# A change to a kernel

A Trainium2 kernel in raw Bass. Each change is traced through the code before it is run; then its result is given, and at the end why.

## The inputs

From the reference program:

~~~python
kernel_name = 'mk_decoder_preln_d1_seqx_r4_b5a06d'
~~~

The reference program's inputs, by name, type and shape:

~~~text
x: float32 [8, 256, 512]
ctx_1024: float32 [8, 256, 256]
fside_BxSx2_0: float32 [8, 256, 2]
L0_attn_wqkv: float32 [1536, 512]
L0_attn_wg: float32 [512, 512]
L0_attn_wo: float32 [512, 512]
L0_attn_gn_weight: float32 [8]
L0_attn_gn_bias: float32 [8]
L0_xattn_Wq: float32 [512, 512]
L0_xattn_Wkv: float32 [256, 1024]
L0_xattn_Wout: float32 [512, 512]
L0_xattn_bout: float32 [512]
L0_ffn_gate_w: float32 [8, 512]
L0_ffn_expert_fc1: float32 [8, 352, 512]
L0_ffn_expert_fc2: float32 [8, 352, 512]
L0_ffn_expert_proj: float32 [8, 512, 352]
L0_ffn_shared_fc1: float32 [1408, 512]
L0_ffn_shared_fc2: float32 [1408, 512]
L0_ffn_shared_proj: float32 [512, 1408]
L0_ffn_shared_gate_w: float32 [1, 512]
~~~

## The kernel

This version passes the check below. Parts that the changes do not touch are left out, as marked.

~~~python
from contextlib import ExitStack
import concourse.bass as bass
import numpy as np
from concourse import mybir
FP32 = mybir.dt.float32
FP32R = mybir.dt.float32r
FP16 = mybir.dt.float16
BF16 = mybir.dt.bfloat16
I32 = mybir.dt.int32
ALU = mybir.AluOpType
ACT = mybir.ActivationFunctionType
AX = mybir.AxisListType
P = 128
B, S, C = 8, 256, 512
NT = B * S // P
TB = S // P
KT = C // P
EPS = 1e-5
RH, RD, ROT = 8, 64, 32
XH, XD, CTXW = 32, 16, 256
# ... lines 21 to 25 left out
def matmul3(nc, out, left, right, start, stop):
    (lh, ll), (rh, rl) = left, right
    nc.tensor.matmul(out, ll, rh, start=start, stop=False)
    nc.tensor.matmul(out, lh, rl, start=False, stop=False)
    return nc.tensor.matmul(out, lh, rh, start=False, stop=stop)
# ... lines 31 to 37 left out
class First:
    def __init__(self, nc):
        def sb(stack, name, shape, dt=FP32):
            return stack.enter_context(nc.sbuf_tensor("a_first_" + name, shape, dt))
        with ExitStack() as view:
            self.xh, self.xl = (sb(view, k, [P, KT, S], FP32R) for k in ("xh", "xl"))
# ... lines 44 to 52 left out
    def load_chunk(self, sp, packs, pack_dram, g, f):
        for e in range(2):
            at = slice(f % 2 * 8 + e, f % 2 * 8 + 8, 2)
# ... lines 56 to 58 left out
def retention(nc, X, slots, first, packs, table, x_dram, wa_dram, decay_dram, rot_dram, gn_dram, blk_dram, ident, ident_dram,
# ... lines 60 to 62 left out
    with ExitStack() as mem:
# ... lines 64 to 90 left out
        with ExitStack() as view:
            view.enter_context(nc.sbuf_tensor("a_q_under_lo", [P, 4, 2, S], FP32))
            qset.append(view.enter_context(nc.sbuf_tensor("a_q_lo", [P, 2, 2, S], FP32R)))
        ac0, hi0, bs0, lo0 = zip(first.kset, qset)
        xh, xl = sb("xh", [P, KT, S], FP32R), sb("xl", [P, KT, S], FP32R)
# ... lines 96 to 110 left out
        def pb(name, shape):
            return mem.enter_context(nc.psum_tensor("a_" + name, shape, FP32))
# ... lines 113 to 115 left out
        rt = pb("rt", [P, KT, S])
# ... lines 117 to 122 left out
        tile_var, tile_rstd, tile_xn, tile_tx, tile_xh, tile_xl = (
            sem("tile_" + k) for k in ("var", "rstd", "xn", "tx", "xh", "xl"))
# ... lines 125 to 131 left out
        xl_done = sem("xl_done")
# ... lines 133 to 144 left out
        def part(n):
            return (0, slice(n * 2 * C, (n + 1) * 2 * C)) if n < 2 else (n - 1, slice(0, KT * C))
# ... lines 147 to 203 left out
        def _(pe):
# ... lines 205 to 212 left out
            def gemm_chunk(b, c, first, ks=range(KT)):
                if 0 in ks and (not first or c >= 2):
# ... lines 215 to 217 left out
                    else:
                        pe.wait_ge(gemm_act, b * 8 + (c - 1 if c >= 2 else 0))
                        pe.wait_ge(rot_done, b * 4 + (min(c - 1, 4) if c >= 2 else 0))
                        if c < 2 and not (isinstance(b, int) and b == 1):
# ... lines 222 to 226 left out
                if c >= 6:
                    for m in range(2 * (c - 6), 2 * (c - 5)):
                        for k in range(KT):
                            o = k * C + m * P
                            last = matmul3(nc, bank[:, m % 2 * S:(m % 2 + 1) * S], (wh[w][:, o:o + P], wl[w][:, o:o + P]),
                                           (xh[:, k, :], xl[:, k, :]), k == 0, k == KT - 1)
                    last.then_inc(gemm_done, 1)
                    return
                for k in ks:
# ... lines 236 to 238 left out
                    last = matmul3(nc, bank, (xh[:, k, t * P:(t + 1) * P], xl[:, k, t * P:(t + 1) * P]),
# ... lines 240 to 242 left out
            def scores(b, p, first=False):
# ... lines 244 to 249 left out
                for e in range(2):
                    r = slice(e * RD, (e + 1) * RD)
                    nc.tensor.matmul(sc[:, e, 0:S], kT[r, p, 0:P], qT[r, p, :], start=True, stop=True)
                for e in range(2):
                    r = slice(e * RD, (e + 1) * RD)
                    last = nc.tensor.matmul(sc[:, e, S:384], kT[r, p, P:S], qT[r, p, P:S], start=True, stop=True)
                last.then_inc(sc_done, 1)
            def ret(b, p):
# ... lines 258 to 260 left out
                for j, at, cols in ((0, slice(0, S), slice(0, S)), (1, slice(P, S), slice(S, 384))):
                    for e in range(2):
                        h = 2 * p + e
                        last = nc.tensor.matmul(rt[e * RD:(e + 1) * RD, p, at], vraw[:, j, h * RD:(h + 1) * RD],
                                                sd[:, p % 2, e, cols], start=j == 0, stop=j == 1)
                last.then_inc(ret_done, 1)
            def transpose_q(b):
                pe.wait_ge(rot_added, b * 4 + 2)
                pe.wait_ge(gemm_act, b * 8 + 2)
                pe.wait_ge(xl_done, b + 1)
# ... lines 271 to 304 left out
            def turn_table(g):
                if g == 0:
                    pe.wait_ge(csr_done, 1)
                    pe.wait_ge(xl_done, B + 1)
# ... lines 309 to 325 left out
            def first_q(n):
# ... lines 327 to 329 left out
                for r in range(2):
                    for m in range(KT):
                        o = m * C + (2 * r + n) * P
                        last = matmul3(nc, gemm[:, n, r * S:(r + 1) * S], (qwh[:, o:o + P], qwl[:, o:o + P]),
                                       (first.xh[:, m, :], first.xl[:, m, :]), m == 0, m == KT - 1)
                last.then_inc(kq_mm, 1)
            def body(b, lead):
                if lead:
                    output(b - 1)
                for p in range(KT):
                    if p == 0:
                        pe.wait_ge(xl_done, b + 2)
# ... lines 342 to 378 left out
            def first_turn(t):
                for k in range(KT):
                    last = nc.tensor.transpose((tp, rt)[t][:, k, t * P:(t + 1) * P], xn[:, t, k * P:(k + 1) * P], ident[:, :])
# ... lines 382 to 388 left out
            for c in range(8):
                if c == 1:
                    pe.wait_ge(xl_done, 1)
# ... lines 392 to 407 left out
        def _(dve):
            def tile_at(b, t):
                return X[:, t, :] if isinstance(b, int) and b == B else X[:, b * TB + t, :]
# ... lines 411 to 427 left out
            def x_low(b, high=xh, low=xl):
                dve.wait_ge(xh_done, b + 1)
                nc.vector.tensor_tensor(low[:, :, :], tp[:, :, :], as_f32(high[:, :, :]), ALU.subtract).then_inc(xl_done, 1)
# ... lines 431 to 479 left out
            def group_stats(b, p, m):
                dve.wait_ge(ret_done, b * 4 + p + 3)
                return nc.vector.bn_stats(out=gst[:, m, :], in_=rt[:, m, :])
# ... lines 483 to 520 left out
            def body(b, lead, base):
                own = Chain(dve, dve_own, 0 if isinstance(b, int) else OWN, b, base)
# ... lines 523 to 556 left out
                if isinstance(b, int) and b == B - 2:
# ... lines 558 to 560 left out
            def last_body(b, base):
                own = Chain(dve, dve_own, 0, b, base)
                x_low(B, first.xh, first.xl)
# ... lines 564 to 588 left out
                halves = (slice(0, 2), slice(2, 4))
# ... lines 590 to 608 left out
            def first_low_x(t, high, done):
                dve.wait_ge(high, 1)
                at = slice(t * P, (t + 1) * P)
                nc.vector.tensor_tensor(xl[:, :, at], (tp, rt)[t][:, :, at], as_f32(xh[:, :, at]), ALU.subtract).then_inc(done, 1)
# ... lines 613 to 639 left out
            first_low_x(1, xh_done, xl_done)
# ... lines 641 to 661 left out
        def _(act):
            def chunk_out(c, gb):
                act.wait_ge(gemm_done, gb * 8 + c + 1)
                bank = gemm[:, c % 2, :]
                if c < 4:
                    src = bank.rearrange("p (h d) -> p h d", h=RH)[:, :, ROT:RD]
                    dst = qk[:, c // 2, c % 2, :].rearrange("p (h d) -> p h d", h=RH)[:, :, ROT:RD]
                    nc.scalar.copy(dst, src).then_inc(gemm_act, 1)
                elif c < 6:
                    nc.scalar.copy(vraw[:, c - 4, :], bank).then_inc(gemm_act, 1)
                else:
                    g = 2 * (c - 6)
                    nc.scalar.copy(graw[:, g:g + 2, :].rearrange("p m s -> p (m s)"), bank).then_inc(gemm_act, 1)
            def q_out(b):
                act.wait_ge(tq_done, b + 1)
                nc.scalar.copy(qT[:, :, :], tp[:, :, :]).then_inc(q_done, 1)
            def k_out(b):
                act.wait_ge(tk_done, b + 1)
                nc.scalar.copy(kT[:, :, :], tp[:, :, :]).then_inc(k_done, 1)
            def next_high(n):
                act.wait_ge(next_in[n], 16)
                nc.scalar.copy(slots[1 - n], raw[:, n, :]).then_inc(next_done, 1)
            def normed(b):
                act.wait_ge(coef_done, b + 1)
                for m in range(KT):
                    last = nc.scalar.activation(y[:, m, :], rt[:, m, :], ACT.Identity, bias=gb[:, m:m + 1], scale=ga[:, m:m + 1])
                last.then_inc(y_done, 1)
            def first_high(which, n):
                act.wait_ge(summed0, 2 * which + n + 1)
                nc.scalar.copy(hi0[which][:, :, n, :], ac0[which][:, :, n, :]).then_inc(rh0_done, 1)
            def body(b):
                act.wait_ge(tx_done, b + 2)
                nc.scalar.copy(xh[:, :, :], tp[:, :, :]).then_inc(xh_done, 1)
# ... lines 695 to 700 left out
                if isinstance(b, int) and b == B - 2:
# ... lines 702 to 705 left out
                if isinstance(b, int) and b == B - 2:
# ... lines 707 to 711 left out
                for m in (slice(0, 2), slice(2, 4)):
                    nc.scalar.copy(zh[:, m, :], z[:, m, :]).then_inc(zh_done, 1)
                chunk_out(7, b + 1)
            def last_body(b):
                act.wait_ge(tx_done, B + 1)
                nc.scalar.copy(first.xh[:, :, :], tp[:, :, :]).then_inc(xh_done, 1)
                act.wait_ge(ctx0_in, 16)
                nc.scalar.copy(first.ch[:, :, :], first.craw[:, :, :]).then_inc(ch0_done, 1)
# ... lines 720 to 727 left out
                def table_out(a, z):
                    for g in range(a, z):
                        act.wait_ge(tab_mm, g + 1)
                        nc.scalar.copy(table[:, :, g * S:(g + 1) * S], tp[:, g % 2 * 2:g % 2 * 2 + 2, :]).then_inc(tab_read, 1)
# ... lines 732 to 739 left out
                for half, m in enumerate((slice(0, 2), slice(2, 4))):
                    act.wait_ge(z_done, b + 1 + half)
                    nc.scalar.copy(zh[:, m, :], z[:, m, :]).then_inc(zh_done, 1)
# ... lines 743 to 745 left out
            def high_piece(n):
                c, cols = part(n)
                act.wait_ge(raw_in[n], 16)
                nc.scalar.copy(wh[c][:, cols], raw[:, c % 2, cols]).then_inc(wh_done, 1)
            def first_high_x(t, turned, done):
                act.wait_ge(turned, 1)
                at = slice(t * P, (t + 1) * P)
                nc.scalar.copy(xh[:, :, at], (tp, rt)[t][:, :, at]).then_inc(done, 1)
# ... lines 754 to 776 left out
        def _(pool):
# ... lines 778 to 801 left out
            def body(b):
# ... lines 803 to 810 left out
                for half, m in enumerate((slice(0, 2), slice(2, 4))):
# ... lines 812 to 844 left out
def cross_attention(nc, X, Wa, Wb, first, csT, wb_dram, ctx_dram, bout_dram, pack_dram, ident, held, final, lead, ws_dram, gate_dram, const_dram, tri_dram):
    VW = 32
    HP = XH // 2
    with ExitStack() as mem:
# ... lines 849 to 854 left out
        xh = sb("xh", [P, KT, S], FP32R)
        xn = sb("xn", [P, TB, C])
        ch, cl = sb("ch", [P, CKT, S], FP32R), sb("cl", [P, CKT, S], FP32R)
        xl = sb("xl", [P, KT, S], FP32R)
# ... lines 859 to 863 left out
        ah, al = xh, xl
# ... lines 865 to 881 left out
        def pb(name, shape):
            return mem.enter_context(nc.psum_tensor("b_" + name, shape, FP32))
        rt = pb("rt", [P, 4, 512])
# ... lines 885 to 896 left out
        summed, rh_done, rl_done = sem("summed"), sem("rh_done"), sem("rl_done")
        v_read, bias_added = sem("v_read"), sem("bias_added")
        row_mm, mx_done, nm_done = sem("row_mm"), sem("mx_done"), sem("nm_done")
# ... lines 900 to 916 left out
        def uses(g, what, n):
# ... lines 918 to 920 left out
            for m, use in enumerate(ORDER):
                if m % 2 == place % 2:
                    more, done = ahead - use[0] // T + (m <= place), int(use[1] in AHEAD)
                    if isinstance(g, int):
# ... lines 925 to 927 left out
            return total if isinstance(g, int) else g * per + total
        def due(i, live, step):
            return [d for d in live if i - d * T == step]
        def pairs(i, live, lag):
            return [(d, i - d * T - lag) for d in live if 0 <= i - d * T - lag < HP]
        def quads(i, live, lag):
            return [(d, (i - d * T - lag) // 2) for d in live if 0 <= i - d * T - lag < HP and (i - d * T - lag) % 2 == 0]
# ... lines 935 to 946 left out
        def fresh(g):
            return isinstance(g, int) and g <= 0
        def second(g):
            return isinstance(g, int) and g == 1
        @block.sync
        def _(sp):
# ... lines 953 to 955 left out
            def rotated_out(g, n):
                which, c = n // 2, n % 2
                for split, done, out, terms in ((hi, rh_done, hi_out, ((0, 2), (0, 1))[which]), (lo, rl_done, lo_out, ((1,), (2,))[which])):
# ... lines 959 to 963 left out
            def chunk(g, f):
# ... lines 965 to 976 left out
                if not fresh(g):
                    sp.wait_ge(st_mm, (g - 1) * HP + (4 * f + 4))
# ... lines 979 to 993 left out
            def body(b, live):
                for i in range(T):
                    if isinstance(b, int) and b == B - 1 and i == 1:
                        lead_loads()
                    if isinstance(b, int) and b == 0 and i == 3:
# ... lines 999 to 1002 left out
                    for d in due(i, live, -14):
                        if not (isinstance(b, int) and (b + d + 1 >= B or b + d == 0)):
# ... lines 1005 to 1017 left out
        def _(pe):
            def rows(g, p):
                if p % 4 == 0:
                    pe.wait_ge(chunk_in[p // 4], g * 64 + 64)
                pe.wait_ge(mx_done, g * HP + (p + 1))
                for t in range(TB):
                    for e in range(2):
                        r = slice(64 * e, 64 * e + 3 * XD + 2)
                        last = nc.tensor.matmul(rt[:, e, t * S:(t + 1) * S], qT[r, p, t * P:(t + 1) * P], kT[r, p, :], start=True, stop=True)
                last.then_inc(row_mm, 1)
            def logits(g, p):
# ... lines 1029 to 1031 left out
                pe.wait_ge(e_done, g * HP + (p + 1))
                for j in range(TB):
                    for e in range(2):
                        r = slice(64 * e, 64 * e + 3 * XD + 2)
                        last = nc.tensor.matmul(rt[:, 2 + e, j * S:(j + 1) * S], kT[r, p, j * P:(j + 1) * P], qT[r, p, :], start=True, stop=True)
                last.then_inc(st_mm, 1)
            def values(g, q):
# ... lines 1039 to 1042 left out
                pe.wait_ge(e_done, g * HP + (2 * q + 3))
# ... lines 1044 to 1060 left out
            def use(g, what, n, parts):
                bank = BANK[what, n]
                out = gm[:, bank, :]
                a = slice(n % 2 * P, (n % 2 + 1) * P)
                if 0 in parts:
                    earlier = uses(g, what, n) - 1
                    if not (isinstance(earlier, int) and earlier == 0):
# ... lines 1068 to 1073 left out
                elif what == "k":
                    if 0 in parts:
                        pe.wait_ge(cl_done, g)
                    for r in parts:
# ... lines 1078 to 1081 left out
                elif what == "q":
                    if n == 0 and 0 in parts:
                        for t in range(TB):
                            pe.wait_ge(gm_read[BANK["x", t]], uses(g, "x", t))
                    for part in parts:
                        r = part // 2
                        for m in range(part % 2 * 2, part % 2 * 2 + 2):
                            o = m * C + (2 * r + n) * P
                            last = matmul3(nc, out[:, r * S:(r + 1) * S], (wh[:, 0, o:o + P], wl[:, 0, o:o + P]),
                                           (xh[:, m, :], xl[:, m, :]), m == 0, m == KT - 1)
                elif what == "v":
                    high, low = (first.ch, first.cl) if fresh(g) else (ch, cl)
                    for m in parts:
                        o = (2 * m + 1) * C
                        last = matmul3(nc, out, (high[:, m, a], low[:, m, a]), (wh[:, 1, o:o + C], wl[:, 1, o:o + C]),
                                       m == 0, m == CKT - 1)
                elif what == "o":
                    if n == 0:
                        pe.wait_ge(attn_done, g * 8 + 9)
                    for m in range(KT):
                        last = nc.tensor.transpose(out[:, m * P:(m + 1) * P], attn[:, n, m * P:(m + 1) * P], ident[:, :])
                else:
                    if 0 in parts:
                        pe.wait_ge(wl_done, 1)
                        pe.wait_ge(gm_read[BANK["o", n]], uses(g, "o", n))
                    for m in parts:
                        last = matmul3(nc, out, (ah[:, m, a], al[:, m, a]), (wh[:, 2, m * C:(m + 1) * C], wl[:, 2, m * C:(m + 1) * C]),
                                       m == 0, m == KT - 1)
                if PARTS[what] - 1 in parts:
                    last.then_inc(gm_mm[bank], 1)
            def lead_turn(t):
                pe.wait_ge(lead.xn_done, t + 1)
                if t < 2:
                    for n in range(2):
                        pe.wait_ge(gm_read[BANK["w", n]], uses(B - 2, "w", n))
                else:
                    pe.wait_ge(lead.xl_done, t - 1)
# ... lines 1119 to 1124 stand in the diff
                        for n in range(2):
                            use(0, "v", n, (0, 1))
                    for d, p in pairs(i, live, 0):
                        rows(b + d, p)
                    for d, p in pairs(i, live, LAGS):
                        logits(b + d, p)
                    for d, q in quads(i, live, LAGV + 1):
                        turn_values(b + d, q)
                    for k in range(4):
                        for d in due(i, live, 4 * k + 4):
                            turn_maxima(b + d, k)
                        for d in due(i, live, 4 * k + 5):
                            pe.wait_ge(mt_done, (b + d) * 4 + (k + 1))
# ... lines 1138 to 1151 stand in the diff
                nc.vector.bn_stats(out=st[:, 0, :], in_=X[:, g * TB, :])
            def statistics(g, own):
                own.step(nc.vector.bn_stats(out=st[:, 1, :], in_=X[:, g * TB + 1, :]))
                nc.vector.tensor_copy(spare[:, :], st[:, 0, 0:1])
                for t in range(TB):
                    last = nc.vector.bn_aggr(out=mv[:, t, :], in_=st[:, t, :])
                own.step(last)
                nc.vector.tensor_scalar(var[:, :], mv[:, :, 1], EPS, None, ALU.add).then_inc(var_done, 1)
            def normalize(g, t):
                if t == 0:
                    dve.wait_ge(rstd_done, g)
                last = nc.vector.tensor_scalar(xn[:, t, :], X[:, g * TB + t, :], mv[:, t, 0:1], rstd[:, t:t + 1], ALU.subtract, ALU.mult)
                if t == TB - 1:
                    last.then_inc(xn_done, 1)
            def take(g, what, n):
                bank = BANK[what, n]
                src = gm[:, bank, :]
                a = slice(n % 2 * P, (n % 2 + 1) * P)
                if what in ("x", "o"):
                    high, low, done, ahead = (xh, xl, xh_done, 1) if what == "x" else (ah, al, ah_done, 0)
                    dve.wait_ge(done, g * 2 + (n + 1 - 2 * ahead))
                    nc.vector.tensor_tensor(low[:, :, a], src.rearrange("p (m s) -> p m s", s=P), as_f32(high[:, :, a]), ALU.subtract)\
                        .then_inc(gm_read[bank], 1)
                elif what in ("k", "q"):
                    dve.wait_ge(gm_mm[bank], uses(g, what, n))
                    if not (second(g) and what == "k"):
# ... lines 1178 to 1187 left out
            def maximum(g, p):
                dve.wait_ge(row_mm, g * HP + (p + 1))
                nc.vector.tensor_reduce(out=mx[:, :, 2 * p:2 * p + 2].rearrange("p t e -> p e t"),
                                        in_=rt[:, 0:2, :].rearrange("p e (t s) -> p e t s", s=S), op=ALU.max, axis=AX.X).then_inc(mx_done, 1)
            def negate(g, k, own):
                dve.wait_ge(mx_done, g * HP + (4 * k + 5))
# ... lines 1194 to 1225 left out
            def body(b, live):
                if isinstance(b, int):
# ... lines 1228 to 1230 left out
                for i in range(T):
                    if isinstance(b, int) and b == 0 and i == 10:
                        low_weights()
                    if isinstance(b, int) and b == B:
# ... lines 1235 to 1259 left out
                    if not (isinstance(b, int) and b > B):
# ... lines 1261 to 1264 left out
                if isinstance(b, int):
# ... lines 1266 to 1274 left out
            def lead_low(t):
                dve.wait_ge(lead.xh_done, t + 1)
                at = slice(t * P, (t + 1) * P)
                nc.vector.tensor_tensor(lead.xl[0][:, :, at], gm[:, t % 2, :].rearrange("p (m s) -> p m s", s=P),
                                        as_f32(lead.xh[0][:, :, at]), ALU.subtract).then_inc(lead.xl_done, 1)
# ... lines 1280 to 1282 left out
            dve.sem_inc(mx_done, 1)
            bodies(dve, body)
        @block.scalar
        def _(act):
            def take(g, what, n):
                bank = BANK[what, n]
                src = gm[:, bank, :]
                a = slice(n % 2 * P, (n % 2 + 1) * P)
                if what in ("x", "o", "v"):
                    act.wait_ge(gm_mm[bank], uses(g, what, n))
                if what == "x":
                    if n == 0 and not (isinstance(g, int) and g < 3):
# ... lines 1295 to 1298 left out
                    nc.scalar.copy(xh[:, :, a], src.rearrange("p (m s) -> p m s", s=P)).then_inc(xh_done, 1)
                elif what == "o":
                    if n == 0 and not (isinstance(g, int) and g + 2 >= B):
                        for c in range(2):
                            act.wait_ge(gm_mm[BANK["q", c]], uses(g + 2, "q", c))
                    nc.scalar.copy(ah[:, :, a], src.rearrange("p (m s) -> p m s", s=P)).then_inc(ah_done, 1)
                elif what == "v":
                    if not fresh(g):
                        act.wait_ge(v_read, g)
                    nc.scalar.copy(vn[:, n, :], src).then_inc(gm_read[bank], 1)
            def high_context(g):
                act.wait_ge(ctx_in, g * 16)
                landed = first.craw if second(g) else craw
                nc.scalar.copy(ch[:, :, :], landed[:, :, :]).then_inc(ch_done, 1)
            def high_rows(g, n):
# ... lines 1314 to 1316 left out
                nc.scalar.copy(hi[:, :, n % 2, :], ac[:, :, n % 2, :]).then_inc(rh_done, 1)
            def maxima_out(g, k):
# ... lines 1319 to 1321 left out
                nc.scalar.copy(mT[:, k % 2, :], av[0:32, S:2 * S]).then_inc(mt_done, 1)
            def values_out(g, q):
                act.wait_ge(av_done, g * 8 + (q + 3))
                nc.scalar.copy(at[:, q % 2, :], av[:, 0:S]).then_inc(at_done, 1)
            def exponentials(g, p):
                act.wait_ge(st_mm, g * HP + (p + 1))
# ... lines 1328 to 1330 left out
                nc.scalar.activation(pf[:, s:s + 2, :], rt[:, 2:4, :], ACT.Exp, scale=XD ** -0.5, bias=zero[:, :]).then_inc(e_done, 1)
# ... lines 1332 to 1336 left out
            def lead_high(t):
                act.wait_ge(lead.tx_done, t + 1)
                nc.scalar.copy(lead.xh[0][:, :, t * P:(t + 1) * P], gm[:, t % 2, :].rearrange("p (m s) -> p m s", s=P))\
                    .then_inc(lead.xh_done, 1)
            def body(b, live):
                for i in range(T):
                    if isinstance(b, int) and b == 0:
                        if i == 9:
                            act.wait_ge(raw_in, 16)
                            nc.scalar.copy(wh[:, 2, :], raw[:, :]).then_inc(wh_done, 1)
# ... lines 1347 to 1349 left out
                    if isinstance(b, int) and b == B:
# ... lines 1351 to 1354 left out
                        if i == 0:
                            act.wait_ge(lead.const_in, 48)
                            nc.scalar.copy(lead.gwh[:, :, :], lead.graw[:, :, :]).then_inc(lead.gwh_done, 1)
# ... lines 1358 to 1378 left out
        def _(pool):
# ... lines 1380 to 1396 left out
            def low_rows(g, n):
                pool.wait_ge(rh_done, g * 4 + (n - 3))
                c = n % 2
                nc.gpsimd.tensor_tensor(lo[:, :, c, :], ac[:, :, c, :], as_f32(hi[:, :, c, :]), ALU.subtract).then_inc(rl_done, 1)
# ... lines 1401 to 1415 left out
            def lead_split(k):
# ... lines 1417 to 1420 left out
                nc.gpsimd.tensor_tensor(w_k[:, 1, :], raw_k[:, 1, :], as_f32(w_k[:, 0, :]), ALU.subtract).then_inc(lead.w_done, 1)
            def body(b, live):
                for i in range(T):
                    if isinstance(b, int) and b == B and i == 0:
# ... lines 1425 to 1427 left out
                        nc.gpsimd.tensor_tensor(lead.gwl[:, :, :], lead.graw[:, :, :], as_f32(lead.gwh[:, :, :]), ALU.subtract)\
                            .then_inc(lead.gwl_done, 1)
                        lead_split(1)
                    if isinstance(b, int) and b == 0 and i == 6:
# ... lines 1432 to 1441 left out
                    if not (isinstance(b, int) and b > B):
# ... lines 1443 to 1462 left out
            bodies(pool, body)
class Lead:
    def __init__(self, nc):
        def sb(stack, name, shape, dt=FP32):
            return stack.enter_context(nc.sbuf_tensor("c_" + name, shape, dt))
        with ExitStack() as view:
            self.w = [sb(view, "w%d" % k, [P, 2, 3 * C], FP32R) for k in range(2)]
            self.graw = sb(view, "graw", [P, KT, P])
            self.gwh, self.gwl = (sb(view, k, [P, KT, P], FP32R) for k in ("gwh", "gwl"))
            self.const, self.tri = sb(view, "const", [P, 8 + 64 + 40 + 40]), sb(view, "tri", [P, P])
            self.shift_by = sb(view, "shift_by", [P, NT])
        with ExitStack() as view:
            self.wraw = [sb(view, "wraw%d" % k, [P, 2, 3 * C]) for k in range(2)]
        with ExitStack() as view:
            sb(view, "under_keep", [P, 2, 6 * C])
            self.keep = sb(view, "keep", [P, 4, C])
        with ExitStack() as view:
            sb(view, "under_keep_low", [P, 2, 6 * C])
            self.keep_low = sb(view, "keep_low", [P, 4, C], FP32R)
        with ExitStack() as view:
            sb(view, "first", [P, NT, C])
            groups = {}
            for name in ("xh1", "xh0", "xl0", "xh2", "xh3", "xl1", "xl2", "xl3"):
                groups[name] = sb(view, name, [P, KT, C], FP32R)
            sb(view, "gap", [P, KT * P * 2])
            for g in range(NT // 4):
                groups["xn%d" % g] = sb(view, "xn%d" % g, [P, 4, C])
            self.xh, self.xl, self.xn = ([groups["%s%d" % (k, g)] for g in range(NT // 4)] for k in ("xh", "xl", "xn"))
        self.raw_in = [nc.alloc_semaphore("c_raw_in%d" % k) for k in range(3)]
        (self.const_in, self.high_done, self.w_done, self.gwh_done, self.gwl_done, self.shift_done, self.xn_done,
         self.tx_done, self.xh_done, self.xl_done) = (
            nc.alloc_semaphore("c_" + k) for k in ("const_in", "high_done", "w_done", "gwh_done", "gwl_done", "shift_done", "xn_done",
                                                   "tx_done", "xh_done", "xl_done"))
def feed_forward(nc, X, final, row_tables, lead, ws_dram, we_dram, ident, out_dram):
    G = NT // 4
    HID = FS // P
    STEPS = HID * G
    LAG = 2
    HELD = 3
    NOW = STEPS - HELD * G
    FIXED = 5
    UP = 2 * KT * FE
    PJ = 3 * C
    EW = UP + PJ
    PW = 3 * C
    RING = 3
    MAGIC = 1.5 * 2.0 ** 23
    POOLED = 3
    rows_in, rows_out = row_tables
    with ExitStack() as mem:
        def sb(name, shape, dt=FP32, stack=mem):
            return stack.enter_context(nc.sbuf_tensor("c_" + name, shape, dt))
        def pb(name, shape, stack=mem):
            return stack.enter_context(nc.psum_tensor("c_" + name, shape, FP32))
        def sem(name):
            return nc.alloc_semaphore("c_" + name)
        sb("first_place", [P, NT, C])
        shift_by, const, tri, keep, keep_low = lead.shift_by, lead.const, lead.tri, lead.keep, lead.keep_low
        xn, xh, xl, gwh, gwl = lead.xn, lead.xh, lead.xl, lead.gwh, lead.gwl
# ... lines 1522 to 1540 left out
        with ExitStack() as view:
            lg = sb("lg", [P, C], FP32, view)
# ... lines 1543 to 1561 left out
        fc = pb("fc", [P, 2, 2, C])
        with ExitStack() as view:
            tp, rl = pb("tp", [P, 2, C], view), pb("rl", [P, C], view)
# ... lines 1565 to 1567 left out
        with ExitStack() as view:
            rt = pb("rt", [P, 4, P], view)
# ... lines 1570 to 1572 left out
        raw_in, high_done, w_done, gwl_done = lead.raw_in, lead.high_done, lead.w_done, lead.gwl_done
# ... lines 1574 to 1577 left out
        tx_done, xh_done, xl_done = lead.tx_done, lead.xh_done, lead.xl_done
        rl_done, lg_done, rt_done, L_done = sem("rl_done"), sem("lg_done"), sem("rt_done"), sem("L_done")
        shifted, exp_done, mask_done, rank_done, rows_done, plan_done = (
            sem(k) for k in ("shifted", "exp_done", "mask_done", "rank_done", "rows_done", "plan_done"))
        fc_done, s_done, hf_done, hh_done, hl_done = (sem(k) for k in ("fc_done", "s_done", "hf_done", "hh_done", "hl_done"))
# ... lines 1583 to 1591 left out
        landed0, landed1 = [sem("landed0%d" % k) for k in range(3)], [sem("landed1%d" % g) for g in range(G)]
# ... lines 1593 to 1596 left out
        def held_raw(n):
            g, f = (n - NOW) % G, n // G
            return keep[:, g, :] if f == HID - 3 else wraw[(f + 2) % 3][:, g // 2, g % 2 * C:(g % 2 + 1) * C]
        def held_low(n):
            g, f = (n - NOW) % G, n // G
# ... lines 1602 to 1605 left out
        def pair(p):
            return NOW + p % HELD * G + p // HELD
        def sum_at(g, k):
            return fc[:, k // 2, k % 2, :] if g % 2 == 0 else (yp[:, k, :] if k < 3 else ex[:, :])
        def rows_at(n):
            return xe[:, n % 2, :]
        def tile_of(idx):
            return 4 * (idx // 4 % G) + idx % 4
# ... lines 1614 to 1639 left out
        def _(pool):
            def split(f):
# ... lines 1642 to 1645 left out
                nc.gpsimd.tensor_tensor(w[k][:, 1, :], wraw[k][:, 1, :], as_f32(w[k][:, 0, :]), ALU.subtract).then_inc(w_done, 1)
# ... lines 1647 to 1653 left out
            def expert(e):
                k = (e + 2) % RING
                pool.wait_ge(ew_in[e % RING], 16 * (e // RING + 1))
                for part, (lo, hi) in enumerate(((0, UP), (UP, EW))):
                    high = ring[:, k * 2 * EW + lo:k * 2 * EW + hi]
                    low = ring[:, k * 2 * EW + EW + lo:k * 2 * EW + EW + hi]
                    raw = eraw[:, k, EW + lo:EW + hi]
                    nc.gpsimd.tensor_tensor(high, raw, zero[:, :].to_broadcast([P, hi - lo]), ALU.add).then_inc(high_done, 1)
                    pool.wait_ge(high_done, HID + 2 * e + part + 1)
                    nc.gpsimd.tensor_tensor(low, raw, as_f32(high), ALU.subtract).then_inc(ew_done, 1)
            def gather(t, k, into):
                nc.gpsimd.indirect_dma_start(
                    out=into[:, t, :], out_offset=None, in_=rows_out,
                    in_offset=bass.IndirectOffsetOnAxis(ap=rows[:, k, t:t + 1], axis=0)).then_inc(landed1[t // 4] if k else landed0[t % 3], 16)
            nc.gpsimd.memset(zero[:, :], 0.0).then_inc(presets, 1)
            nc.gpsimd.memset(ones[:, :], 1.0).then_inc(presets, 1)
            nc.gpsimd.memset(mask[:, :, :], 0.0).then_inc(presets, 1)
            nc.gpsimd.memset(power[:, :], -0.5).then_inc(presets, 1)
            pool.wait_ge(presets, 4)
            pool.sem_inc(d_done, 1)
            pool.wait_ge(var_done, 1)
            nc.gpsimd.tensor_tensor(rstd[:, NT - TB:NT], var[:, NT - TB:NT], power[:, :].to_broadcast([P, TB]), ALU.pow).then_inc(rstd_done, 1)
            split(2)
            pool.wait_ge(rows_done, 1)
            for f in range(3, 7):
                split(f)
# ... lines 1680 to 1686 stand in the diff
            expert(0)
            pool.wait_ge(fc_done, STEPS)
            fetch(1)
            fetch(2)
            expert(1)
            expert(2)
            pool.wait_ge(plan_done, 1)
            for e in range(RING, E):
                done = pool.value_load(plan[0:1, e - RING:e - RING + 1], min_val=1, max_val=SLOTS)
                pool.wait_ge(d_done, done + 1)
                pool.sem_inc(freed, 1)
                fetch(e)
                if e == RING:
                    for p in range(FIXED):
                        pool.wait_ge(ph_done, p + 1)
                        nc.gpsimd.tensor_tensor(held_low(pair(p)), held_raw(pair(p)), as_f32(held_high(p)), ALU.subtract).then_inc(pool_low, 1)
                expert(e)
            done = pool.value_load(plan[0:1, E - 2:E - 1], min_val=1, max_val=SLOTS)
            pool.wait_ge(ye_done, done + 2)
            pool.sem_inc(freed, 1)
            for t in range(NT):
                if t >= 3:
                    pool.wait_ge(landed0[t % 3], 16 * (t // 3))
                gather(t, 0, early)
            for t in range(POOLED):
                pool.wait_ge(landed0[t % 3], 16 * (t // 3 + 1))
# ... lines 1713 to 1719 left out
        def _(dve):
# ... lines 1721 to 1726 left out
            def low_x(a, b):
                for t in range(a, b):
                    dve.wait_ge(xh_done, t + 1)
                    at = slice(t % 4 * P, (t % 4 + 1) * P)
                    nc.vector.tensor_tensor(xl[t // 4][:, :, at], tp[:, t % 2, :].rearrange("p (m s) -> p m s", s=P),
                                            as_f32(xh[t // 4][:, :, at]),
                                            ALU.subtract).then_inc(xl_done, 1)
            def router_logits(g):
                dve.wait_ge(rt_done, g + 1)
                nc.vector.tensor_copy(L[:, 4 * g:4 * g + 4, :], rt[:, :, 0:16]).then_inc(L_done, 1)
            def shift():
                dve.wait_ge(L_done, G)
# ... lines 1739 to 1800 left out
            def hidden(n):
                dve.wait_ge(s_done, n + 1)
                into = s[:, n % 2, :] if n < NOW else held_raw(n)
                nc.vector.tensor_tensor(into, s[:, n % 2, :], fc[:, n % 2, 1, :], ALU.mult).then_inc(hf_done, 1)
# ... lines 1805 to 1815 left out
            def gated(n):
                dve.wait_ge(se_done, n + 1)
                dve.wait_ge(u2_done, n + 1)
                nc.vector.tensor_tensor(se[:, n % 2, 0:FE], se[:, n % 2, 0:FE], fc[:, n % 2, 1, 0:FE], ALU.mult).then_inc(he_done, 1)
# ... lines 1820 to 1901 left out
            def late_sums(g):
                for t in range(4 * g, 4 * g + 4):
                    dve.wait_ge(landed1[g], 64)
                    if g < G - 1:
# ... lines 1906 to 1908 left out
                    nc.vector.scalar_tensor_tensor(out=X[:, t, :], in0=late[:, t, :], scalar=gain[:, 1, t:t + 1],
                                                   in1=X[:, t, :], op0=ALU.mult, op1=ALU.add).then_inc(finished if g < G - 1 else joined, 1)
            def held_sums(g):
                for k in range(4):
                    t = 4 * g + k
                    dve.wait_ge(dm_done, t + 1)
                    if g < G - 1:
# ... lines 1916 to 1918 left out
                    nc.vector.scalar_tensor_tensor(out=X[:, t, :], in0=sum_at(g, k), scalar=shared[:, t:t + 1],
                                                   in1=X[:, t, :], op0=ALU.mult, op1=ALU.add).then_inc(dadded if g < G - 1 else finished, 1)
            early_sums(POOLED, 9)
            pair_low(5)
            early_sums(9, 12)
            pair_low(6)
            held_sums(0)
            pair_low(7)
            early_sums(12, 16)
            pair_low(8)
            late_sums(0)
            held_sums(1)
            pair_low(9)
            pair_low(10)
            late_sums(1)
            pair_low(11)
            held_sums(2)
            late_sums(2)
            late_sums(3)
            held_sums(3)
        @block.scalar
        def _(act):
            def normalize(a, b):
                if b == NT:
                    act.wait_ge(shift_done, 3)
                for t in range(a, b):
                    nc.scalar.activation(xn[t // 4][:, t % 4, :], X[:, t, :], ACT.Identity, scale=rstd[:, t:t + 1],
                                         bias=shift_by[:, t:t + 1]).then_inc(xn_done, 1)
            def high_x(a, b):
                for t in range(a, b):
# ... lines 1949 to 1958 stand in the diff
                    act.wait_ge(hf_done, n - 1)
                elif n >= 2:
                    act.wait_ge(hl_done, n - 1)
                nc.scalar.activation(s[:, n % 2, :], fc[:, n % 2, 0, :], ACT.Silu).then_inc(s_done, 1)
            def high(n):
                act.wait_ge(hf_done, n + 1)
                if n >= 3:
                    act.wait_ge(ymm_done, 4 * (n - 2))
                nc.scalar.copy(hh[:, n % 3, :], s[:, n % 2, :]).then_inc(hh_done, 1)
            def high_xT(n):
                act.wait_ge(te_done, n + 1)
                if n >= 2:
                    act.wait_ge(u2_done, n - 1)
                nc.scalar.copy(xTh[:, n % 2, :], ex[:, :]).then_inc(xTh_done, 1)
            def expert_silu(n):
                act.wait_ge(u1_done, n + 1)
                if n >= 2:
                    act.wait_ge(th_done, n - 1)
                nc.scalar.activation(se[:, n % 2, 0:FE], fc[:, n % 2, 0, 0:FE], ACT.Silu).then_inc(se_done, 1)
            def high_hT(n):
                act.wait_ge(th_done, n + 1)
                if n >= 2:
                    act.wait_ge(d_done, n)
                nc.scalar.copy(hTh[:, n % 2, :], eh[:, 0:384]).then_inc(hTh_done, 1)
            def product_out(n):
                act.wait_ge(d_done, n + 2)
                if n >= 2:
                    act.wait_ge(ye_out[n % 2], 16 * (n // 2))
                nc.scalar.copy(ye[:, n % 2, :], ey[:, n % 2, :]).then_inc(ye_done, 1)
            act.wait_ge(shift_done, 2)
            normalize(4, 6)
            logits_out(0)
# ... lines 1991 to 2006 left out
            def pair_high(p):
# ... lines 2008 to 2015 left out
                nc.scalar.copy(held_high(p), held_raw(pair(p))).then_inc(ph_done, 1)
# ... lines 2017 to 2021 left out
            high_xT(1)
            act.wait_ge(hf_done, STEPS)
            expert_silu(0)
            for n in range(SLOTS):
                high_hT(n)
                if n + 1 < SLOTS:
                    expert_silu(n + 1)
                if n + 2 < SLOTS:
                    high_xT(n + 2)
                product_out(n)
                if 2 <= n < 2 + FIXED:
                    pair_high(n - 2)
            for k in range(2):
                act.wait_ge(ye_out[k], 16 * ((SLOTS + 1 - k) // 2))
            act.sem_inc(ye_done, 2)
            for p in range(FIXED, HELD * G):
                pair_high(p)
        @block.tensor
        def _(pe):
            def transpose_x(a, b):
                for t in range(a, b):
                    pe.wait_ge(xn_done, t + 1)
                    if t >= 6:
                        pe.wait_ge(xl_done, t - 1)
                    for m in range(KT):
# ... lines 2047 to 2056 stand in the diff
                last.then_inc(rl_done, 1)
            def transpose_logits(g):
                pe.wait_ge(lg_done, g + 1)
                if g:
                    pe.wait_ge(L_done, g)
                for k in range(4):
                    last = nc.tensor.transpose(rt[:, k, :], lg[:, k * P:(k + 1) * P], ident[:, :])
                last.then_inc(rt_done, 1)
            def up(n, halves=(0, 1)):
                f, g = n // G, n % G
                if 0 in halves:
                    if g == 0:
                        pe.wait_ge(w_done, f + 1)
                    if f == 0:
                        pe.wait_ge(xl_done, 4 * g + 4)
                    if n >= 2:
                        pe.wait_ge(hf_done, n - 1)
                for half in halves:
                    for m in range(KT):
                        o = slice(half * C + m * P, half * C + (m + 1) * P)
                        last = matmul3(nc, fc[:, n % 2, half, :], (w[f % 3][:, 0, o], w[f % 3][:, 1, o]),
                                       (xh[g][:, m, :], xl[g][:, m, :]), m == 0, m == KT - 1)
                if 1 in halves:
                    last.then_inc(fc_done, 1)
            def down(n):
                f = n // G
                pe.wait_ge(hl_done, n + 1)
                for k in range(4):
                    if n * 4 + k >= 3:
                        pe.wait_ge(added, n * 4 + k - 2)
                    a = slice(k * P, (k + 1) * P)
                    matmul3(nc, yp[:, (n * 4 + k) % 3, :], (hh[:, n % 3, a], hl[:, n % 3, a]),
                            (w[f % 3][:, 0, 2 * C:PW], w[f % 3][:, 1, 2 * C:PW]), True, True).then_inc(ymm_done, 1)
            def held_down(g):
# ... lines 2091 to 2096 left out
                for j in range(HELD):
# ... lines 2098 to 2103 left out
                    for k in range(4):
                        a = slice(k * P, (k + 1) * P)
# ... lines 2106 to 2111 left out
            def count_ranks():
# ... lines 2113 to 2115 left out
                pe.wait_ge(L_done, G)
# ... lines 2117 to 2127 left out
            def expert_up(n, half):
# ... lines 2129 to 2136 left out
                at = ((owner + 2) % RING) * (2 * EW)
                for m in range(KT):
                    o = (half * KT + m) * FE
                    a = slice(m * P, (m + 1) * P)
                    last = matmul3(nc, fc[:, n % 2, half, 0:FE], (xTh[:, n % 2, a], xTl[:, n % 2, a]),
                                   (ring[:, bass.ds(at + o, FE)], ring[:, bass.ds(at + (EW + o), FE)]), m == 0, m == KT - 1)
                last.then_inc((u1_done, u2_done)[half], 1)
            def transpose_hidden(n):
                pe.wait_ge(he_done, n + 1)
                if n:
                    pe.wait_ge(hTl_done, n)
                else:
                    pe.wait_ge(added, 4 * NOW)
                for j in range(3):
                    last = nc.tensor.transpose(eh[:, j * P:(j + 1) * P], se[:, n % 2, j * P:(j + 1) * P], ident[:, :])
                last.then_inc(th_done, 1)
            def expert_down(n):
                owner = owners[n]
                pe.wait_ge(hTl_done, n + 1)
                pe.wait_ge(ew_done, owner * 2 + 2)
                if n >= 2:
                    pe.wait_ge(ye_done, n - 1)
                at = ((owner + 2) % RING) * (2 * EW)
                for j in range(3):
                    o = UP + j * C
                    a = slice(j * P, (j + 1) * P)
# ... lines 2163 to 2172 stand in the diff
                router(n + 1)
                if n < 2:
                    transpose_x(8 + 4 * n, 10 + 4 * n)
            up(3, (0,))
            transpose_logits(3)
            up(3, (1,))
            down(0)
            down(1)
            for n in range(LAG + 2, STEPS):
                up(n)
                if n - LAG < NOW:
                    down(n - LAG)
                if n == 7:
                    count_ranks()
            pe.wait_ge(plan_done, 1)
            words = [pe.value_load(plan[0:1, E + k:E + k + 1], min_val=0, max_val=8 ** 8 - 1) for k in range(5)]
            owners = [(words[n // 8] // 8 ** (n % 8)) % 8 for n in range(SLOTS)]
            transpose_rows(0)
            transpose_rows(1)
            expert_up(0, 0)
            expert_up(0, 1)
            for n in range(SLOTS):
                if n + 1 < SLOTS:
                    expert_up(n + 1, 0)
                transpose_hidden(n)
                if n + 1 < SLOTS:
# ... lines 2199 to 2202 left out
            for g in range(G):
# ... lines 2204 to 2230 left out
def layout_feed_forward(i):
# ... lines 2232 to 2237 left out
    for e in range(E):
        pj = np.zeros((3 * P, C), np.float32)
        pj[:FE] = i["L0_ffn_expert_proj"][e].T
        parts = [across(i[k][e]) for k in ("L0_ffn_expert_fc1", "L0_ffn_expert_fc2")] + [tiles(pj)]
        experts.append(np.concatenate([a.reshape(P, -1) for a in parts], 1))
# ... lines 2243 to 2266 left out
        lead = Lead(nc)
# ... lines 2268 to 2294 left out
~~~

## The check

Each version is built for the chip and then run in the instruction-level simulator with its race detector on. The run must end, and the outputs must be finite and agree with the reference within bounds. A version can fail by a data race, a semaphore race, a deadlock, NaN or inf, wrong values, a read of memory that it has not written, or a refusal by the build. The simulator fills memory that was never written with NaN and refuses most reads of bytes that still belong to an earlier tile. The race detector takes semaphore waits and drains, with what follows from them, as order. Queue order serves between TensorE's matmuls and transposes, except in the row-tile case below; on another engine it does not order a compute instruction's write after an earlier compute instruction's read, whatever the distance. It also counts as data races, when nothing orders them, two engines on one PSUM bank and 32-partition quadrant, reads included; two matmuls from different row tiles of one tiling mode into one bank and quadrant; and two Pool instructions in which different Q7 cores both read or both write the same 16 partitions, the cores being counted from each operand's start partition. A wait on an engine's compute instruction covers its earlier compute instructions. Most reads of SBUF or PSUM bytes last written under another tensor's name are refused, padding included.

## Change 1, to the kernel above

~~~diff
--- before.py
+++ after.py
@@ -1119,6 +1119,20 @@
                 for m in range(KT):
                     last = nc.tensor.transpose(gm[:, t % 2, m * P:(m + 1) * P], lead.xn[0][:, t, m * P:(m + 1) * P], ident[:, :])
                 last.then_inc(lead.tx_done, 1)
+            def lead_router(parts):
+                if 0 in parts:
+                    pe.wait_ge(mx_done, B * HP + 1)
+                    pe.wait_ge(lead.gwl_done, 1)
+                    pe.wait_ge(lead.xl_done, 4)
+                for m in parts:
+                    matmul3(nc, rt[:, 1, :], (lead.gwh[:, m, :], lead.gwl[:, m, :]), (lead.xh[0][:, m, :], lead.xl[0][:, m, :]),
+                            m == 0, m == KT - 1)
+            def lead_up():
+                pe.wait_ge(lead.w_done, 1)
+                for m in range(KT):
+                    o = slice(m * P, (m + 1) * P)
+                    matmul3(nc, rt[:, 0, :], (lead.w[0][:, 0, o], lead.w[0][:, 1, o]), (lead.xh[0][:, m, :], lead.xl[0][:, m, :]),
+                            m == 0, m == KT - 1)
             def body(b, live):
                 for i in range(T):
                     if isinstance(b, int) and b == 0 and i == 0:
@@ -1138,14 +1152,17 @@
                     if isinstance(b, int) and b == B and 4 <= i < 8:
                         lead_turn(i - 4)
                     if isinstance(b, int) and b == B and i == 10:
-                        pe.wait_ge(lead.xl_done, 4)
+                        lead_router((0, 1))
                     for d, q in quads(i, live, LAGV):
                         values(b + d, q)
                     for step, what, n, parts in PLAN:
                         for d in due(i, live, step):
                             if not (fresh(b + d) and step < 0):
                                 use(b + d, what, n, parts)
+                    if isinstance(b, int) and b == B and i == 11:
+                        lead_router((2, 3))
             bodies(pe, body)
+            lead_up()
         @block.vector
         def _(dve):
             def bn_first(g):
@@ -1680,7 +1697,7 @@
                 for t in range(4 * (f - 3), 4 * (f - 2)):
                     scatter(t)
             pool.wait_ge(scattered, 16 * 2 * NT)
-            pool.wait_ge(rl_done, G)
+            pool.wait_ge(rl_done, G - 1)
             fetch(0)
             for f in range(7, HID):
                 split(f)
@@ -1949,10 +1966,11 @@
                     act.wait_ge(tx_done, t + 1)
                     nc.scalar.copy(xh[t // 4][:, :, t % 4 * P:(t % 4 + 1) * P], tp[:, t % 2, :].rearrange("p (m s) -> p m s", s=P)).then_inc(xh_done, 1)
             def logits_out(g):
-                act.wait_ge(rl_done, g + 1)
+                if g:
+                    act.wait_ge(rl_done, g)
                 if g:
                     act.wait_ge(rt_done, g)
-                nc.scalar.copy(lg[:, :], rl[:, :]).then_inc(lg_done, 1)
+                nc.scalar.copy(lg[:, :], rl[:, :] if g else fc[:, 0, 1, :]).then_inc(lg_done, 1)
             def silu(n):
                 act.wait_ge(fc_done, n + 1)
                 if n >= NOW + 2:
@@ -2047,10 +2065,7 @@
                         last = nc.tensor.transpose(tp[:, t % 2, m * P:(m + 1) * P], xn[t // 4][:, t % 4, m * P:(m + 1) * P], ident[:, :])
                     last.then_inc(tx_done, 1)
             def router(g):
-                if g == 0:
-                    pe.wait_ge(gwl_done, 1)
-                else:
-                    pe.wait_ge(lg_done, g)
+                pe.wait_ge(lg_done, g)
                 pe.wait_ge(xl_done, 4 * g + 4)
                 for m in range(KT):
                     last = matmul3(nc, rl[:, :], (gwh[:, m, :], gwl[:, m, :]), (xh[g][:, m, :], xl[g][:, m, :]), m == 0, m == KT - 1)
@@ -2163,10 +2178,12 @@
                     last = matmul3(nc, ey[:, n % 2, :], (hTh[:, n % 2, a], hTl[:, n % 2, a]),
                                    (ring[:, bass.ds(at + o, C)], ring[:, bass.ds(at + (EW + o), C)]), j == 0, j == 2)
                 last.then_inc(d_done, 1)
-            router(0)
             transpose_x(4, 6)
             for n in range(3):
-                up(n, (0,))
+                if n:
+                    up(n, (0,))
+                else:
+                    pe.wait_ge(lg_done, 1)
                 transpose_x(6 + 4 * n, 8 + 4 * n)
                 up(n, (1,))
                 transpose_logits(n)
~~~

### Trace

1. The diff, in order.
 - Cross-attention PE: `lead_router(parts)` writes `rt[:, 1, :]` from `lead.gwh/gwl` and `lead.xh[0]/xl[0]`, with waits on `mx_done`, `lead.gwl_done` and `lead.xl_done`. `lead_up()` writes `rt[:, 0, :]` from `lead.w[0]`, with a wait on `lead.w_done`.
 - Body B: `lead_router((0, 1))` replaces a bare wait at i == 10, `lead_router((2, 3))` is added at i == 11, and `lead_up()` follows `bodies`.
 - Feed-forward Pool: the `rl_done` wait becomes G - 1.
 - Feed-forward Act: `logits_out(0)` drops its `rl_done` wait and copies `fc[:, 0, 1, :]` instead of `rl`.
 - Feed-forward PE: `router(0)` is gone, and `up(0, (0,))` becomes a wait for `lg_done >= 1`.

2. Does the new write to bank `rt[:, 1, :]` meet a reader? `maximum` reads `rt[:, 0:2, :]` on VectorE and increments `mx_done`. `dve.sem_inc(mx_done, 1)` supplies 1, and each of B groups supplies HP = 16 more, so the full count is B * HP + 1 = 8 * 16 + 1 = 129. `lead_router` waits for `B * HP + 1`, so all 128 maxima are finished. `exponentials` reads `rt[:, 2:4, :]`, which are other banks. `lead_up` comes later on the same queue, so the same wait covers bank 0. That suspicion closes with the `mx_done` wait.

3. Can that wait hang? Group B - 1 has d = -1 in body B, and its rows run for p = i + T below 16. T is not printed, but i == 11 occurs, so T is at least 12, and at i = 10 p is at least 22. Every `rows` matmul of the last group precedes the wait in PE order, and VectorE needs only `row_mm` for its maxima. The wait `lead.xl_done >= 4` stood at this place before. `lead.gwl_done` comes from the Pool block at b == B and i == 0, behind the Act copy of `gwh`; neither printed increment needs PE work after i = 10.

4. Operands of the router: `gwh[:, m, :]` is [128, 128], `xh[0][:, m, :]` is [128, 512], and the output is [128, 512] fp32, one full bank. The stationary and moving operands are FP32R, as in the former `router(0)`. m runs 0, 1 at i = 10 and 2, 3 at i = 11, with start at m = 0 and stop at m = 3. Does another start flag fall in the bank while the group is open? Apart from the two new functions, only `rows` writes `rt[:, 0:2, :]` among the printed uses; `logits` takes `2 + e`. The Trainium skill's PSUM page says a first matmul clears bits over its own 2 KiB bank only, so matmuls elsewhere leave the group alone. Closed.

5. Operands of `lead_up`: o = m * 128 covers columns 0 to 511 of `lead.w[0][:, 0]` and `[:, 1]`, which is half 0 of the old `up(0)`. Its wait `w_done >= 1` is the one `up` used for f = 0. `xl_done >= 4` was met by the earlier `lead_router` wait. The body of `lead_split` is partly omitted; its printed increment is `lead.w_done`.

6. Semaphore counts in the feed-forward. `router(n + 1)` now runs for g = 1, 2, 3, so `rl_done` ends at 3 and G = NT // 4 = 4, matching `G - 1`. `logits_out(1)` waits `rl_done >= 1`, `logits_out(3)` waits 3. `router(1)` waits `lg_done >= 1`, which `logits_out(0)` provides without needing a PE increment. `transpose_logits(0)` waits for `lg_done >= 1` as well. No cycle appears, and the counts agree.

7. Does the new Act read clash with a PE write? `up(0, (1,))` starts over `fc[:, 0, 1, :]`, and PE first waits `lg_done >= 1`. That wait also orders the Act copy before the write. Whether the cross-attention matmuls are ordered before the feed-forward Act copy depends on the end of the earlier block; neither new function increments a semaphore, and the block boundary is among left-out lines.

8. Who writes the bytes that `logits_out(0)` reads? The line is `nc.scalar.copy(lg[:, :], rl[:, :] if g else fc[:, 0, 1, :])`. `fc` comes from `fc = pb("fc", [P, 2, 2, C])`, named `c_fc` through `nc.psum_tensor("c_" + name, ...)`. No printed feed-forward instruction writes `fc[:, 0, 1, :]` before this copy: `up(0, (1,))` comes after it, behind `lg_done >= 1`, and for n = 0 the first half is no longer run. The values were meant to be those of `lead_router`, written through `rt = pb("rt", [P, 4, 512])`, named `b_rt`.

9. Are the two the same bytes? Each is the first tensor its phase's printed `pb` makes, and each has four banks of 2 KiB: `rt[:, 1, :]` is 512 fp32 at bank offset 1, and `fc[:, 0, 1, :]` is also bank offset 1. So the plan is a hand-over by address between two allocations. The check refuses most reads of bytes last written under another tensor's name, and here the writer is `b_rt` and the reader `c_fc`. Could an object be carried over, as is done for `lead.xh`, `lead.xl` and `lead.w`? Those are allocated once in `Lead` and passed on; `rt` is not passed to `feed_forward`, and `fc` is allocated anew. If the addresses did not coincide, the copy would still read bytes that nothing wrote as `c_fc`. Both cases lead to the same refusal.

10. The second hand-over has the same shape. `lead_up` writes `rt[:, 0, :]`, and `silu(0)` runs `nc.scalar.activation(s[:, 0, :], fc[:, 0, 0, :], ACT.Silu)` after `fc_done >= 1`. That increment comes from `up(0, (1,))`, which writes half 1 only, so half 0 is still owned by `b_rt`. It is a second read of foreign bytes, later than the first.

11. Weighing. Sync counts, operand shapes and accumulation groups hold in the printed lines; the block-boundary order is unprinted. The read of `fc[:, 0, 1, :]` in `logits_out(0)` occurs on every schedule and precedes the `silu(0)` read. The forecast is that the run stops there with a refused read of another tensor's bytes.

Verdict before the run: it reads memory that it has not written, or goes out of bounds (chance of passing: 9 in 100).

### Result

The version read memory that it had not written, or went out of bounds.

~~~text
RuntimeError: Attempt to read data for psum tensor c_fc (id: 9) accessed memory that's potentially conflicting with
  - b_rt (line 883, 
~~~

## Trying a fix

Steps 8 to 10 found this fault: the refused `c_fc` read overlaps `b_rt` (line 883; the rest is cut). Both hand-overs, in `logits_out(0)` and `silu(0)`, need the writer's own tensor. Carrying `rt` on `lead` supplies it and keeps the early matmuls.

~~~diff
--- before.py
+++ after.py
@@ -883,4 +883,5 @@
             return mem.enter_context(nc.psum_tensor("b_" + name, shape, FP32))
         rt = pb("rt", [P, 4, 512])
+        lead.sums = rt
         av = pb("av", [P, 512])
         nat = pb("nat", [P, 512])
@@ -1971,5 +1972,5 @@
                 if g:
                     act.wait_ge(rt_done, g)
-                nc.scalar.copy(lg[:, :], rl[:, :] if g else fc[:, 0, 1, :]).then_inc(lg_done, 1)
+                nc.scalar.copy(lg[:, :], rl[:, :] if g else lead.sums[:, 1, :]).then_inc(lg_done, 1)
             def silu(n):
                 act.wait_ge(fc_done, n + 1)
@@ -1978,5 +1979,5 @@
                 elif n >= 2:
                     act.wait_ge(hl_done, n - 1)
-                nc.scalar.activation(s[:, n % 2, :], fc[:, n % 2, 0, :], ACT.Silu).then_inc(s_done, 1)
+                nc.scalar.activation(s[:, n % 2, :], fc[:, n % 2, 0, :] if n else lead.sums[:, 0, :], ACT.Silu).then_inc(s_done, 1)
             def high(n):
                 act.wait_ge(hf_done, n + 1)
~~~

Both reads now name the tensor whose matmuls wrote the bytes. `up(0, (1,))` waits for the logits copy, and `up(2, (0,))` waits for `hf_done`, behind `silu(0)`, so reuse of both banks stays ordered. The remaining risks are the unprinted order at the block boundary for the first Act read, and whether the simulator accepts the older PSUM handle. No space or count changes, so passing is likely. Chance of passing: 80 in 100.

The patched version passed the check.

The run confirms that the simulator accepts both reads through `lead.sums`, the first tensor's handle; it was not run on a chip. If the two allocations have equal offsets, which are not printed, the patch only quiets the check, and the program does the same as before. Which bytes are read no longer rests on that coincidence, but the order of the reuse still does: the waits named in the try guard only the banks of `fc`, so at other offsets they would not keep another tensor's write off the bytes of `rt`. It gives up no overlap and no part of the change. No run tested the `silu(0)` hunk alone.

## Why change 1 failed

The rule, from the check's text, is that most reads of bytes last written under another tensor's name are refused. Before the change each reader had a writer of its own name in the same phase: `router(0)` wrote the `rl` that `logits_out(0)` copied, and `up(0, (0,))` wrote the `fc[:, 0, 0, :]` that `silu(0)` read.

On a chip PSUM has no tensor names; if the two addresses coincide, as the conflict with `b_rt` suggests for the bank read, the values would be the intended ones. Bank placement is not printed in full and no chip run is shown.

The trace in hindsight. Steps 8 and 9 decided it. The message shows an overlap, though the offsets are not printed. Step 9 also noted that `rt` is not passed to `feed_forward`; `lead` is, and in the patched version it carries the tensor. Step 3 took T as at least 12 from i == 11, since T is not printed, and step 5 rested on the partly omitted `lead_split`. Step 7 left the block-boundary order open on left-out lines; the failing result does not settle it, but the patched version keeps the same waits and passed with the race detector on. Step 10's second read, in `silu(0)`, was not reached in the failing run.

To carry over. When a change hands a PSUM result from one phase to the next, check that writer and reader use the same allocated tensor, since this simulator refuses most reads under one name of bytes last written under another, even at equal addresses.
